# A change to a kernel

A Trainium2 kernel in Tile for eight cores. Each change is traced through the code before it is run; then its result is given, and at the end why.

## The inputs

From the reference program:

~~~python
kernel_name = 'mk_xattn_seq_d2_seqx_r4_e73dd4'
~~~

The reference program's inputs, by name, type and shape, before any split over the cores:

~~~text
x: bfloat16 [64, 128, 320]
ctx_768: bfloat16 [64, 128, 192]
L0_xattn_Wq: bfloat16 [320, 320]
L0_xattn_Wk: bfloat16 [192, 320]
L0_xattn_Wv: bfloat16 [192, 320]
L0_xattn_Wq_ca: bfloat16 [4, 320]
L0_xattn_Wk_ca: bfloat16 [192, 320]
L0_xattn_Wv_ca: bfloat16 [192, 320]
L0_xattn_Wout: bfloat16 [320, 320]
L0_xattn_b_out: bfloat16 [320]
L1_xattn_n1_g: bfloat16 [320]
L1_xattn_n1_b: bfloat16 [320]
L1_xattn_q1: bfloat16 [320, 320]
L1_xattn_k1: bfloat16 [320, 320]
L1_xattn_v1: bfloat16 [320, 320]
L1_xattn_o1_w: bfloat16 [320, 320]
L1_xattn_o1_b: bfloat16 [320]
L1_xattn_n2_g: bfloat16 [320]
L1_xattn_n2_b: bfloat16 [320]
L1_xattn_q2: bfloat16 [320, 320]
L1_xattn_k2: bfloat16 [192, 320]
L1_xattn_v2: bfloat16 [192, 320]
L1_xattn_o2_w: bfloat16 [320, 320]
L1_xattn_o2_b: bfloat16 [320]
L1_xattn_n3_g: bfloat16 [320]
L1_xattn_n3_b: bfloat16 [320]
L1_xattn_ff_w1: bfloat16 [320, 2560]
L1_xattn_ff_b1: bfloat16 [2560]
L1_xattn_ff_w2: bfloat16 [1280, 320]
L1_xattn_ff_b2: bfloat16 [320]
~~~

## The kernel

This version passes the check below.

~~~python
import concourse.bass as bass
import concourse.tile as tile
from concourse import mybir
from contextlib import ExitStack
F32 = mybir.dt.float32
BF = mybir.dt.bfloat16
AF = mybir.ActivationFunctionType
OP = mybir.AluOpType
AX = mybir.AxisListType
NB = 8
D = 320
DP = 384
C = 192
CP = 256
K3 = (0, 1, 2)
K2 = (0, 1)
SC0 = 40.0 ** -0.5
SC1 = 16.0 ** -0.5
RLO = 1e-30
RHI = 1e30
def input_shard_spec():
    ax = ("core_a", "core_b", "hbm")
    return {"x": (ax, None, None), "ctx_768": (ax, None, None)}
def kernel(tc: tile.TileContext, ins: dict, outs: list) -> None:
    nc = tc.nc
    out = outs[0]
    ins = {k: v[tuple(slice(None) for _ in v.shape)] for k, v in ins.items()}
    es = ExitStack()
    with es:
        cp = es.enter_context(tc.tile_pool(name="const", bufs=1))
        wp = es.enter_context(tc.tile_pool(name="work", bufs=2))
        att = ExitStack()
        ap_ = att.enter_context(tc.tile_pool(name="attc", bufs=1))
        ps = es.enter_context(tc.psum_pool(name="ps", bufs=1))
        def mm_ps(shape, dt=F32, name="mm"):
            return ps.tile(shape, dt, name=name, tag="mm", bufs=4)
        def ev(eng, o, i):
            if eng == "v":
                nc.vector.tensor_copy(out=o, in_=i)
            elif eng == "s":
                nc.scalar.copy(out=o, in_=i)
            else:
                nc.gpsimd.tensor_copy(out=o, in_=i)
        xg, cg = [], []
        for g in range(2):
            xg.append(ap_.tile([128, 4, DP], BF, name=f"x_in{g}"))
            cg.append(ap_.tile([128, 4, CP], BF, name=f"c_in{g}"))
        def load_act(g):
            nc.sync.dma_start(out=cg[g][:, :, 0:C], in_=ins["ctx_768"][4 * g : 4 * g + 4].rearrange("b s d -> s b d"))
            nc.scalar.dma_start(out=xg[g][:, :, 0:D], in_=ins["x"][4 * g : 4 * g + 4].rearrange("b s d -> s b d"))
        def alloc_w(name, rows, cols, pad=0, pool=None):
            return (pool or ap_).tile([128, (rows + 127) // 128, cols + pad], BF, name="w_" + name)
        def load_w(t, name, rows, cols, e0, e1):
            full = rows // 128
            src = ins[name]
            e0.dma_start(out=t[:, 0:full, 0:cols], in_=src[0 : full * 128, :].rearrange("(c p) n -> p c n", p=128))
            rem = rows - full * 128
            if rem:
                e1.dma_start(out=t[0:rem, full, 0:cols], in_=src[full * 128 : rows, :])
        wq = wp.tile([128, 3, DP], BF, name="w_wq", tag="bq")
        wk = wp.tile([128, 2, D], BF, name="w_wk", tag="bk")
        wv = alloc_w("wv", C, D)
        wqca = ap_.tile([4, DP], BF, name="wqca")
        wkca = alloc_w("wkca", C, D, 64)
        wvca = alloc_w("wvca", C, D, 64)
        wout = alloc_w("wout", D, D)
        q1 = alloc_w("q1", D, D, 64)
        k1 = alloc_w("k1", D, D, 64)
        v1 = alloc_w("v1", D, D)
        o1 = alloc_w("o1", D, D)
        q2 = alloc_w("q2", D, D, 64)
        k2 = alloc_w("k2", C, D, 64)
        v2 = alloc_w("v2", C, D)
        o2 = alloc_w("o2", D, D)
        w1 = alloc_w("w1", D, 2560, pool=cp)
        w2 = alloc_w("w2", 1280, D, pool=cp)
        vecs = cp.tile([6, DP], BF, name="vecs")
        b2bc = cp.tile([128, D], BF, name="b2bc")
        ident = cp.tile([128, 128], BF, name="ident")
        nc.gpsimd.memset(ident[:], 1.0)
        nc.gpsimd.affine_select(out=ident[:], in_=ident[:], pattern=[[-1, 128]], compare_op=OP.is_equal,
                                fill=0.0, base=0, channel_multiplier=1)
        nc.vector.memset(cg[0][:, :, C:CP], 0.0)
        nc.vector.memset(xg[0][:, :, D:DP], 0.0)
        nc.vector.memset(wk[64:128, 1, :], 0.0)
        nc.vector.memset(wq[64:128, 2, :], 0.0)
        nc.vector.memset(wqca[:, D:DP], 0.0)
        nc.vector.memset(cg[1][:, :, C:CP], 0.0)
        nc.vector.memset(xg[1][:, :, D:DP], 0.0)
        for t in (wv, wkca, wvca, k2, v2):
            nc.vector.memset(t[64:128, 1, :], 0.0)
        nc.vector.memset(wq[:, :, D:DP], 0.0)
        for t in (wkca, wvca):
            nc.vector.memset(t[:, :, D:DP], 0.0)
        for t in (wout, q1, k1, v1, o1, q2, o2, w1):
            nc.vector.memset(t[64:128, 2, :], 0.0)
        nc.vector.memset(vecs[:, D:DP], 0.0)
        load_act(0)
        load_w(wk, "L0_xattn_Wk", C, D, nc.sync, nc.sync)
        load_w(wq, "L0_xattn_Wq", D, D, nc.scalar, nc.scalar)
        nc.scalar.dma_start(out=wqca[:, 0:D], in_=ins["L0_xattn_Wq_ca"])
        load_w(wv, "L0_xattn_Wv", C, D, nc.sync, nc.sync)
        load_act(1)
        load_w(wkca, "L0_xattn_Wk_ca", C, D, nc.sync, nc.sync)
        load_w(wvca, "L0_xattn_Wv_ca", C, D, nc.sync, nc.sync)
        load_w(wout, "L0_xattn_Wout", D, D, nc.sync, nc.sync)
        load_w(q1, "L1_xattn_q1", D, D, nc.sync, nc.sync)
        load_w(k1, "L1_xattn_k1", D, D, nc.sync, nc.sync)
        load_w(v1, "L1_xattn_v1", D, D, nc.sync, nc.sync)
        load_w(o1, "L1_xattn_o1_w", D, D, nc.sync, nc.sync)
        load_w(k2, "L1_xattn_k2", C, D, nc.sync, nc.sync)
        load_w(v2, "L1_xattn_v2", C, D, nc.sync, nc.sync)
        load_w(q2, "L1_xattn_q2", D, D, nc.sync, nc.sync)
        load_w(o2, "L1_xattn_o2_w", D, D, nc.sync, nc.sync)
        load_w(w1, "L1_xattn_ff_w1", D, 2560, nc.sync, nc.sync)
        load_w(w2, "L1_xattn_ff_w2", 1280, D, nc.sync, nc.sync)
        def load_small():
            nc.gpsimd.dma_start(out=wout[64:65, 2, 0:D], in_=ins["L0_xattn_b_out"].unsqueeze(0))
            for i, n in enumerate(["n1_g", "n1_b", "n2_g", "n2_b", "n3_g", "n3_b"]):
                nc.gpsimd.dma_start(out=vecs[i : i + 1, 0:D], in_=ins["L1_xattn_" + n].unsqueeze(0))
            nc.gpsimd.dma_start(out=o1[64:65, 2, 0:D], in_=ins["L1_xattn_o1_b"].unsqueeze(0))
            nc.gpsimd.dma_start(out=o2[64:65, 2, 0:D], in_=ins["L1_xattn_o2_b"].unsqueeze(0))
            nc.gpsimd.dma_start(out=w1[64:65, 2, :], in_=ins["L1_xattn_ff_b1"].unsqueeze(0))
            nc.gpsimd.dma_start(out=b2bc[:], in_=ins["L1_xattn_ff_b2"].unsqueeze(0).to_broadcast([128, D]))
        neghalf = cp.tile([128, 4], F32, name="neghalf")
        nc.vector.memset(neghalf[:], -0.5)
        sel4 = ap_.tile([128, 4], BF, name="sel4")
        nc.gpsimd.memset(sel4[:], 1.0)
        nc.gpsimd.affine_select(out=sel4[:], in_=sel4[:], pattern=[[-1, 4]], compare_op=OP.is_equal,
                                fill=0.0, base=-124, channel_multiplier=1)
        rsel = ap_.tile([128, 4, 4, 8, 4], BF, name="rsel")
        nc.vector.memset(rsel[:], 0.0)
        for b in range(4):
            nc.vector.tensor_copy(out=rsel[:, b, b], in_=sel4[:].unsqueeze(1).to_broadcast([128, 8, 4]))
        hmask = ap_.tile([128, 8], F32, name="hmask")
        hm4 = ap_.tile([128, 8, 4], F32, name="hm4")
        nc.gpsimd.memset(hm4[:], 1.0)
        nc.gpsimd.affine_select(out=hm4[:], in_=hm4[:], pattern=[[-4, 8], [-32, 4]], compare_op=OP.is_ge,
                                fill=0.0, base=0, channel_multiplier=1)
        nc.gpsimd.affine_select(out=hm4[:], in_=hm4[:], pattern=[[4, 8], [32, 4]], compare_op=OP.is_ge,
                                fill=0.0, base=3, channel_multiplier=-1)
        nc.vector.tensor_reduce(out=hmask[:], in_=hm4[:], op=OP.add, axis=AX.X)
        hm = ap_.tile([128, 3, 8], F32, name="hm")
        nc.gpsimd.memset(hm[:], 1.0)
        nc.gpsimd.affine_select(out=hm[:], in_=hm[:], pattern=[[128, 3], [-40, 8]], compare_op=OP.is_ge,
                                fill=0.0, base=0, channel_multiplier=1)
        nc.gpsimd.affine_select(out=hm[:], in_=hm[:], pattern=[[-128, 3], [40, 8]], compare_op=OP.is_ge,
                                fill=0.0, base=39, channel_multiplier=-1)
        par4 = ap_.tile([128, 4], F32, name="par4")
        nc.gpsimd.memset(par4[:], 1.0)
        nc.gpsimd.affine_select(out=par4[:], in_=par4[:], pattern=[[-32, 4]], compare_op=OP.is_ge,
                                fill=0.0, base=0, channel_multiplier=1)
        nc.gpsimd.affine_select(out=par4[:], in_=par4[:], pattern=[[32, 4]], compare_op=OP.is_ge,
                                fill=0.0, base=15, channel_multiplier=-1)
        par = ap_.tile([128, 2], F32, name="par")
        nc.vector.tensor_reduce(out=par[:, 0:1], in_=par4[:], op=OP.add, axis=AX.X)
        nc.vector.tensor_scalar(out=par[:, 1:2], in0=par[:, 0:1], scalar1=-1.0, scalar2=1.0, op0=OP.mult, op1=OP.add)
        va0 = [ap_.tile([128, 4, 8, 41], BF, name=f"va0_{g}") for g in range(2)]
        xa = [ap_.tile([128, 4, 8, 41], BF, name=f"xa_{g}") for g in range(2)]
        va1 = [ap_.tile([128, 4, 20, 17], BF, name=f"va1_{g}") for g in range(2)]
        va2 = [ap_.tile([128, 4, 20, 17], BF, name=f"va2_{g}") for g in range(2)]
        vwm = [ap_.tile([128, 4, D], BF, name=f"vwm_{g}") for g in range(2)]
        gts = [ap_.tile([128, 128], BF, name=f"gt_{g}") for g in range(2)]
        abuf = [ap_.tile([128, 4, DP], BF, name=f"a_{g}") for g in range(2)]
        lnh = [cp.tile([128, 4, DP], BF, name=f"lnh_{g}") for g in range(2)]
        yb = [cp.tile([128, 4, D], F32, name=f"y_{g}") for g in range(2)]
        hTs = [cp.tile([128, 3, 512], BF, name=f"h3T{g}") for g in range(2)]
        rcs = cp.tile([128, 2, 4, 56], F32, name="rcs")
        ones = cp.tile([128, 128], BF, name="ones")
        nc.vector.memset(ones[:], 1.0)
        for g in range(2):
            nc.vector.memset(xa[g][:, :, :, 40:41], 1.0)
            nc.vector.memset(va0[g][:, :, :, 40:41], 1.0)
            nc.vector.memset(vwm[g][:], 0.0)
            for t in (abuf[g], lnh[g]):
                nc.vector.memset(t[:, :, D:DP], 0.0)
                nc.vector.memset(t[:, :, D : D + 1], 1.0)
            nc.vector.memset(va1[g][:, :, :, 16:17], 1.0)
            nc.vector.memset(va2[g][:, :, :, 16:17], 1.0)
        def t3():
            return wp.tile([128, 3, 512], BF, name="T", tag="T3", bufs=3)
        def tr_b(src, dst, b, n, eng):
            p = mm_ps([128, n, 128], BF)
            for c in range(n):
                nc.tensor.transpose(p[:, c, :], src[:, b, 128 * c : 128 * c + 128], ident[:])
            ev(eng, dst[:, :, 128 * b : 128 * b + 128], p[:])
        def proj_T(w, ks, lo, src):
            p = mm_ps([128, 512])
            for c in ks:
                nc.tensor.matmul(p[:], lhsT=w[:, c, lo : lo + 128], rhs=src[:, c, :], start=(c == 0), stop=(c == ks[-1]))
            return p
        def proj_v(w, ks, src, dst, nh, dh, b, eng):
            p = mm_ps([128, D])
            for c in ks:
                nc.tensor.matmul(p[:], lhsT=src[:, c, 128 * b : 128 * b + 128], rhs=w[:, c, 0:D],
                                 start=(c == 0), stop=(c == ks[-1]))
            ev(eng, dst[:, b, :, 0:dh], p[:].rearrange("p (h d) -> p h d", h=nh))
        def s_tile():
            return ps.tile([128, 512], F32, name="s", tag="s", bufs=4)
        exps = []
        def p_tile(long):
            return wp.tile([128, 512], BF, name="pT", tag="pM" if long else "pT", bufs=8 if long else 14)
        def exp_tile(s, nk, scale, long=False):
            t = p_tile(long)
            exps.append(nc.scalar.activation(out=t[0:nk, :], in_=s[0:nk, :], func=AF.Exp, scale=scale))
            return t
        def safe_tile(items, nk, scale, long=False):
            s = s_tile()
            for i, (q, k) in enumerate(items):
                nc.tensor.matmul(s[:, 128 * i : 128 * i + nk], lhsT=q, rhs=k, start=True, stop=True)
            sv = s[:].rearrange("p (i k) -> p i k", i=4)[:, :, 0:nk]
            mx = wp.tile([128, 4], F32, name="smx", tag="smx")
            nc.vector.tensor_reduce(out=mx[:], in_=sv, op=OP.max, axis=AX.X)
            d = wp.tile([128, 4, 128], F32, name="sd", tag="sd")
            nc.vector.tensor_tensor(out=d[:, :, 0:nk], in0=sv, in1=mx[:].unsqueeze(2).to_broadcast([128, 4, nk]),
                                    op=OP.subtract)
            e = wp.tile([128, 4, 128], BF, name="se", tag="se", bufs=1)
            nc.scalar.activation(out=e[:, :, 0:nk], in_=d[:, :, 0:nk], func=AF.Exp, scale=scale)
            p = mm_ps([128, 512], BF)
            for i in range(4):
                nc.tensor.transpose(p[0:nk, 128 * i : 128 * i + 128], e[:, i, 0:nk], ident[:])
            t = p_tile(long)
            nc.vector.tensor_copy(out=t[0:nk, :], in_=p[0:nk, :])
            return t
        def pv(slots, nk, va, b, nh, dh, dst, rc):
            o = ps.tile([128, nh, dh + 1], F32, name="pv", tag="mm", bufs=4)
            for h in range(nh):
                t, off = slots[(b, h)]
                nc.tensor.matmul(o[:, h, :], lhsT=t[0:nk, off : off + 128], rhs=va[0:nk, b, h, :], start=True, stop=True)
            nc.vector.reciprocal(out=rc, in_=o[:, :, dh])
            nc.vector.tensor_tensor(out=dst[:, b, 0:D].rearrange("p (h d) -> p h d", h=nh), in0=o[:, :, 0:dh],
                                    in1=rc.unsqueeze(2).to_broadcast([128, nh, dh]), op=OP.mult)
        def ln_b(g, b):
            y, h = yb[g][:, b, :], lnh[g]
            st = wp.tile([128, 6], F32, name="st", tag="st", bufs=8)
            mv = wp.tile([128, 2], F32, name="mv", tag="mv", bufs=8)
            rs = wp.tile([128, 1], F32, name="rs", tag="rs", bufs=8)
            nc.vector.bn_stats(out=st[:], in_=y)
            nc.vector.bn_aggr(out=mv[:], in_=st[:])
            ve = wp.tile([128, 1], F32, name="ve", tag="ve", bufs=8)
            nc.gpsimd.tensor_scalar(out=ve[:], in0=mv[:, 1:2], scalar1=1.0, scalar2=1e-5, op0=OP.mult, op1=OP.add)
            nc.gpsimd.tensor_tensor(out=rs[:], in0=ve[:], in1=neghalf[:, 0:1], op=OP.pow)
            nc.vector.tensor_scalar(out=h[:, b, 0:D], in0=y, scalar1=mv[:, 0:1], scalar2=rs[:, 0:1],
                                    op0=OP.subtract, op1=OP.mult)
        def ln3_tr(g, q):
            p = mm_ps([128, 3, 2, 128], BF)
            for e in range(2):
                for c in range(3):
                    nc.tensor.transpose(p[:, c, e, :], lnh[g][:, 2 * q + e, 128 * c : 128 * c + 128], ident[:])
            for c in range(3):
                dst = hTs[g][:, c, 256 * q : 256 * q + 256].rearrange("p (e s) -> p e s", e=2)
                if c == 1:
                    nc.vector.tensor_scalar(out=dst, in0=p[:, c], scalar1=gv[:, c, 4:5], scalar2=gv[:, c, 5:6],
                                            op0=OP.mult, op1=OP.add)
                else:
                    nc.scalar.activation(out=dst, in_=p[:, c], func=AF.Identity, scale=gv[:, c, 4:5], bias=gv[:, c, 5:6])
        def ln_tr(g, b):
            tr_b(lnh[g], hTs[g], b, 3, "s")
        def outproj_b(g, b, aT, w, resid, extra=None):
            p = mm_ps([128, D])
            for c in K3:
                nc.tensor.matmul(p[:], lhsT=aT[:, c, 128 * b : 128 * b + 128], rhs=w[:, c, 0:D],
                                 start=(c == 0), stop=(c == 2 and extra is None))
            if extra is not None:
                nc.tensor.matmul(p[:], lhsT=extra[0][:], rhs=extra[1][:, b, :], start=False, stop=True)
            nc.vector.tensor_tensor(out=yb[g][:, b, :], in0=p[:], in1=resid[:, b, 0:D], op=OP.add)
            ln_b(g, b)
        wqp = ap_.tile([128, 3, 8, 64], BF, name="wqp")
        wkp = ap_.tile([128, 2, 8, 64], BF, name="wkp")
        nc.gpsimd.memset(wkp[:, :, :, 40:64], 0.0)
        nc.gpsimd.memset(wqp[:, :, :, 40:64], 0.0)
        for c in K2:
            nc.vector.tensor_copy(out=wkp[:, c, :, 0:40], in_=wk[:, c, :].rearrange("p (h d) -> p h d", h=8))
        for c in K3:
            nc.vector.tensor_copy(out=wqp[:, c, :, 0:40], in_=wq[:, c, 0:D].rearrange("p (h d) -> p h d", h=8))
        wqpv = wqp[:].rearrange("p c h d -> p c (h d)")
        wkpv = wkp[:].rearrange("p c h d -> p c (h d)")
        wqcab = ap_.tile([128, 3, 4, 8, 4], BF, name="wqcab")
        wqT = ap_.tile([128, 3, DP], BF, name="wqT")
        def prep_l0():
            tp = mm_ps([128, 3, 4], BF)
            for c in K3:
                nc.tensor.transpose(tp[:, c, :], wqca[:, 128 * c : 128 * c + 128], ident[0:4, 0:4])
            for c in K3:
                nc.vector.tensor_tensor(out=wqcab[:, c],
                                        in0=tp[:, c, :].unsqueeze(1).unsqueeze(1).to_broadcast([128, 4, 8, 4]),
                                        in1=hm[:, c, :].unsqueeze(1).unsqueeze(3).to_broadcast([128, 4, 8, 4]), op=OP.mult)
            for c in K3:
                tp = mm_ps([128, DP], BF)
                for c2 in K3:
                    nc.tensor.transpose(tp[:, 128 * c2 : 128 * c2 + 128], wq[:, c2, 128 * c : 128 * c + 128], ident[:])
                ev("v", wqT[:, c, :], tp[:])
        gv = cp.tile([128, 3, 6], F32, name="gv")
        bcol = ap_.tile([128, 2, 3, 128], BF, name="bcol")
        def prep_vecs():
            nc.vector.memset(bcol[:], 0.0)
            tp = mm_ps([128, 3, 6], BF)
            for c in K3:
                nc.tensor.transpose(tp[:, c, :], vecs[:, 128 * c : 128 * c + 128], ident[0:6, 0:6])
            ev("v", gv[:], tp[:])
            nc.vector.memset(gv[64:65, 2, 4:5], 1.0)
            for i in range(2):
                ev("v", bcol[:, i, :, 64], tp[:, :, 2 * i + 1])
        def dup3(w, ks):
            for c in ks:
                nc.vector.tensor_copy(out=w[:, c, 320:384], in_=w[:, c, 256:320])
        def fold(w, li, n, bias=True, off=0):
            sl = slice(off, off + n)
            if bias:
                p = mm_ps([128, 512])
                for c in K3:
                    nc.tensor.matmul(p[:, 0:n], lhsT=bcol[:, li, c, :], rhs=w[:, c, sl], start=(c == 0),
                                     stop=(c == 2))
                ev("v", w[64:128, 2, sl], p[64:128, 0:n])
            for c in K3:
                r = 64 if c == 2 else 128
                nc.gpsimd.tensor_scalar(out=w[0:r, c, sl], in0=w[0:r, c, sl], scalar1=gv[0:r, c, 2 * li : 2 * li + 1],
                                        scalar2=0.0, op0=OP.mult, op1=OP.add)
        st0 = {}
        def l0_front(g, first=True):
            x, ct = xg[g], cg[g]
            ctxT = wp.tile([128, 2, 512], BF, name="ctxT", tag="T2")
            xT = t3()
            qT = wp.tile([128, 4, 512], BF, name="qT0", tag="bq")
            kT = wp.tile([128, 4, 512], BF, name="kT0", tag="bk")
            for b in range(4):
                tr_b(ct, ctxT, b, 2, "sv"[b % 2])
                tr_b(x, xT, b, 3, "vs"[b % 2])
                yield 0.6
            for b in range(4):
                nc.gpsimd.tensor_copy(out=xa[g][:, b, :, 0:40], in_=x[:, b, 0:D].rearrange("p (h d) -> p h d", h=8))
            casel = wp.tile([128, 4, 64, 2], BF, name="casel", tag="casel", bufs=1)
            nc.gpsimd.tensor_copy(out=casel[:], in_=ct[:, :, 0:C].rearrange("p b (k e) -> p b k e", e=3)[:, :, :, 0:2])
            nc.gpsimd.tensor_copy(out=casel[:, :, 63, 1:2], in_=ct[:, :, 191:192])
            if g == 0 and first:
                prep_l0()
                yield 1.0
            cap = mm_ps([128, 128])
            for b in range(4):
                nc.tensor.matmul(cap[:], lhsT=rsel[:, b].rearrange("p b h t -> p (b h t)"),
                                 rhs=casel[:, b].rearrange("p k e -> p (k e)"), start=(b == 0), stop=(b == 3))
            caexp = wp.tile([128, 8, 128], BF, name="caexp", tag="caexp")
            nc.vector.tensor_tensor(out=caexp[:], in0=cap[:].unsqueeze(1).to_broadcast([128, 8, 128]),
                                    in1=hmask[:].unsqueeze(2).to_broadcast([128, 8, 128]), op=OP.mult)
            gp = mm_ps([128, 512])
            for c in K3:
                nc.tensor.matmul(gp[:], lhsT=wqcab[:, c].rearrange("p b h t -> p (b h t)"), rhs=xT[:, c, :],
                                 start=(c == 0), stop=(c == 2))
            for b in range(4):
                ev("v", gts[g][32 * b : 32 * b + 32, :], gp[32 * b : 32 * b + 32, 128 * b : 128 * b + 128])
            yield 1.2
            for m in range(4):
                ev("v" if m % 2 else "s", kT[:, m, :], proj_T(wkpv, K2, 128 * m, ctxT)[:])
                ev("s" if m % 2 else "v", qT[:, m, :], proj_T(wqpv, K3, 128 * m, xT)[:])
                yield 1.4
            for b in range(4):
                proj_v(wv, K2, ctxT, va0[g], 8, 40, b, "vs"[b % 2])
                yield 0.35
            cax = ctxT[:].rearrange("p c (b s) -> p c b s", b=4)[:, :, :, 124:128]
            kb = wp.tile([128, 3, 4, 8, 4], BF, name="kb", tag="kb", bufs=1)
            vb = wp.tile([128, 3, 4, 8, 4], BF, name="vb", tag="vb", bufs=1)
            for w, dst in ((wkca, kb), (wvca, vb)):
                p = mm_ps([128, 3, 16])
                for m in K3:
                    for c in K2:
                        nc.tensor.matmul(p[:, m, :], lhsT=w[:, c, 128 * m : 128 * m + 128], rhs=cax[:, c],
                                         start=(c == 0), stop=(c == 1))
                for m in K3:
                    nc.vector.tensor_tensor(
                        out=dst[:, m],
                        in0=p[:, m, :].rearrange("p (b t) -> p b t", b=4).unsqueeze(2).to_broadcast([128, 4, 8, 4]),
                        in1=hm[:, m, :].unsqueeze(1).unsqueeze(3).to_broadcast([128, 4, 8, 4]), op=OP.mult)
                yield 0.4
            mp = mm_ps([128, 3, 128])
            for m in K3:
                for c in K3:
                    nc.tensor.matmul(mp[:, m, :], lhsT=wqT[:, c, 128 * m : 128 * m + 128],
                                     rhs=kb[:, c].rearrange("p b h t -> p (b h t)"), start=(c == 0), stop=(c == 2))
            msb = wp.tile([128, 3, 128], BF, name="msb", tag="msb")
            ev("v", msb[:], mp[:])
            vp = mm_ps([128, D])
            for c in K3:
                nc.tensor.matmul(vp[:], lhsT=vb[:, c].rearrange("p b h t -> p (b h t)"), rhs=wout[:, c, :],
                                 start=(c == 0), stop=(c == 2))
            for b in range(4):
                ev("v", vwm[g][32 * b : 32 * b + 32, b, :], vp[32 * b : 32 * b + 32, :])
            yield 1.0
            st0[g] = (ctxT, qT, kT, caexp, msb)
        def l0_attn(g, safe=False):
            _, qT, kT, caexp, msb = st0[g]
            a1, a0 = lnh[g], abuf[g]
            a1T, a0T = t3(), t3()
            ca, sl0 = {}, {}
            def ca_round(hh):
                sl = [] if safe else [s_tile() for _ in range(4)]
                for b, s in enumerate(sl):
                    nc.tensor.matmul(s[:], lhsT=gts[g][32 * b : 32 * b + 32, :],
                                     rhs=caexp[32 * b : 32 * b + 32, 4 * hh : 4 * hh + 4, :].rearrange("p h k -> p (h k)"),
                                     start=True, stop=True)
                for b in range(4):
                    if safe:
                        rows = slice(32 * b, 32 * b + 32)
                        t = safe_tile([(caexp[rows, 4 * hh + k, :], gts[g][rows, :]) for k in range(4)], 128, SC0)
                    else:
                        t = exp_tile(sl[b], 128, SC0)
                    for k in range(4):
                        ca[(b, 4 * hh + k)] = (t, 128 * k)
            def scores(b):
                if not safe:
                    sl = [s_tile(), s_tile()]
                    for k in range(4):
                        for j in range(2):
                            nc.tensor.matmul(sl[j][0:124, 128 * k : 128 * k + 128],
                                             lhsT=kT[64 * j : 64 * j + 64, k, 128 * b : 128 * b + 124],
                                             rhs=qT[64 * j : 64 * j + 64, k, 128 * b : 128 * b + 128], start=True, stop=True)
                for j in range(2):
                    if safe:
                        rows = slice(64 * j, 64 * j + 64)
                        t = safe_tile([(qT[rows, k, 128 * b : 128 * b + 128], kT[rows, k, 128 * b : 128 * b + 124])
                                       for k in range(4)], 124, SC0)
                    else:
                        t = exp_tile(sl[j], 124, SC0)
                    for k in range(4):
                        sl0[(b, 2 * k + j)] = (t, 128 * k)
            ca_round(0)
            yield 0.6
            ca_round(1)
            yield 0.6
            for i in range(11):
                if i < 4:
                    scores(i)
                if 1 <= i <= 4:
                    tr_b(a1, a1T, i - 1, 3, "s")
                yield 0.7
                if i < 4:
                    pv(ca, 128, xa[g], i, 8, 40, a1, rcs[:, g, i, 0:8])
                if 2 <= i <= 5:
                    tr_b(a0, a0T, i - 2, 3, "s")
                yield 0.6
                if 1 <= i <= 4:
                    pv(sl0, 124, va0[g], i - 1, 8, 40, a0, rcs[:, g, i - 1, 8:16])
                if i == 5:
                    s3 = mm_ps([128, 128])
                    for b in range(4):
                        for c in K3:
                            nc.tensor.matmul(s3[:, 32 * b : 32 * b + 32], lhsT=a1T[:, c, 128 * b : 128 * b + 128],
                                             rhs=msb[:, c, 32 * b : 32 * b + 32], start=(c == 0), stop=(c == 2))
                    mx = wp.tile([128, 32], F32, name="mx3", tag="mx3")
                    s3v = s3[:].rearrange("p (n t) -> p n t", t=4)
                    nc.vector.tensor_reduce(out=mx[:], in_=s3v, op=OP.max, axis=AX.X)
                    e3 = wp.tile([128, 32, 4], F32, name="e3", tag="e3")
                    nc.vector.tensor_tensor(out=e3[:], in0=s3v, in1=mx[:].unsqueeze(2).to_broadcast([128, 32, 4]),
                                            op=OP.subtract)
                    nc.scalar.activation(out=e3[:], in_=e3[:], func=AF.Exp, scale=SC0)
                    sm = wp.tile([128, 32], F32, name="sm3", tag="sm3")
                    nc.vector.tensor_reduce(out=sm[:], in_=e3[:], op=OP.add, axis=AX.X)
                    nc.vector.reciprocal(out=sm[:], in_=sm[:])
                    p3 = wp.tile([128, 128], BF, name="p3", tag="p3")
                    nc.vector.tensor_tensor(out=p3[:].rearrange("p (n t) -> p n t", t=4), in0=e3[:],
                                            in1=sm[:].unsqueeze(2).to_broadcast([128, 32, 4]), op=OP.mult)
                if i == 6:
                    tp3 = mm_ps([128, 128], BF)
                    nc.tensor.transpose(tp3[:], p3[:], ident[:])
                    p3T = wp.tile([128, 128], BF, name="p3T", tag="p3T")
                    ev("v", p3T[:], tp3[:])
                if 6 <= i <= 9:
                    outproj_b(g, i - 6, a0T, wout, xg[g], extra=(p3T, vwm[g]))
                if 7 <= i <= 10:
                    ln_tr(g, i - 7)
                yield 0.6
        def l1_attn(g, wq_, wk_, wv_, wo_, ctx, va, ro, safe=False):
            hT = hTs[g]
            kin, ks = (st0[g][0], K2) if ctx else (hT, K3)
            qm = wp.tile([128, 2, 3, 4, 128], BF, name="qm", tag="bq")
            kt = wp.tile([128, 3, 512], BF, name="kt", tag="bk")
            def qproj(m):
                p = proj_T(wq_, K3, 128 * m, hT)
                pv4 = p[:].rearrange("p (b s) -> p b s", b=4)
                nc.scalar.mul(out=qm[:, 0, m], in_=pv4, mul=par[:, 0:1])
                nc.vector.tensor_scalar(out=qm[:, 1, m], in0=pv4, scalar1=par[:, 1:2], scalar2=None, op0=OP.mult)
            def kproj(m):
                ev("s", kt[:, m, :], proj_T(wk_, ks, 128 * m, kin)[:])
            def vproj(b):
                proj_v(wv_, ks, kin, va, 20, 16, b, "vs"[b % 2])
            if ctx:
                for m in (2, 0, 1):
                    kproj(m)
                    yield 0.6
                for b in range(4):
                    vproj(b)
                    yield 0.4
                for m in (2, 0, 1):
                    qproj(m)
                    yield 0.8
            else:
                for m in (2, 0, 1):
                    qproj(m)
                    yield 0.8
                    kproj(m)
                    yield 0.8
                for b in range(4):
                    vproj(b)
                    yield 0.5
            slots = {}
            def round_(items, long=False):
                sl = [] if safe else [s_tile() for _ in range(4)]
                for i in range(0 if safe else 2):
                    for j in range(4):
                        b, m = items[j][i]
                        nc.tensor.matmul(sl[j][:, 256 * i : 256 * i + 256],
                                         lhsT=kt[32 * j : 32 * j + 32, m, 128 * b : 128 * b + 128],
                                         rhs=qm[32 * j : 32 * j + 32, :, m, b, :],
                                         start=True, stop=True)
                for j in range(4):
                    if safe:
                        rows = slice(32 * j, 32 * j + 32)
                        t = safe_tile([(qm[rows, e, m, b, :], kt[rows, m, 128 * b : 128 * b + 128])
                                       for b, m in items[j] for e in range(2)], 128, SC1, long)
                    else:
                        t = exp_tile(sl[j], 128, SC1, long)
                    for i in range(2):
                        b, m = items[j][i]
                        hb = 8 * m + 2 * (j if m < 2 else j % 2)
                        slots[(b, hb)] = (t, 256 * i)
                        slots[(b, hb + 1)] = (t, 256 * i + 128)
            round_([[(0, 2), (1, 2)], [(0, 2), (1, 2)], [(2, 2), (3, 2)], [(2, 2), (3, 2)]], long=True)
            yield 1.0
            a = abuf[g]
            aT = t3()
            for i in range(7):
                if i < 4:
                    round_([[(i, 0), (i, 1)] for _ in range(4)])
                if 2 <= i <= 5:
                    tr_b(a, aT, i - 2, 3, "v")
                yield 0.8
                if 1 <= i <= 4:
                    pv(slots, 128, va, i - 1, 20, 16, a, rcs[:, g, i - 1, ro : ro + 20])
                yield 0.6
                if 2 <= i <= 5:
                    outproj_b(g, i - 2, aT, wo_, yb[g])
                if ctx:
                    if i in (4, 6):
                        ln3_tr(g, i // 2 - 2)
                elif 3 <= i <= 6:
                    ln_tr(g, i - 3)
                yield 0.9
        def chain(g, safe=False):
            yield from l0_front(g, first=not safe)
            yield from l0_attn(g, safe)
            yield from l1_attn(g, q1, k1, v1, o1, False, va1[g], 16, safe)
            yield from l1_attn(g, q2, k2, v2, o2, True, va2[g], 36, safe)
        def prep1():
            load_small()
            prep_vecs()
            yield 1.0
            dup3(k1, K3)
            dup3(q1, K3)
            for w in (q1, v1):
                fold(w, 0, w.shape[2])
                yield 1.0
            fold(k1, 0, DP, bias=False)
            yield 1.0
        def prep2():
            dup3(q2, K3)
            dup3(k2, K2)
            fold(q2, 1, DP)
            yield 1.0
        def weave(gens):
            live = [list(x) for x in gens]
            while live:
                cur = min(live, key=lambda x: x[0])
                try:
                    cur[0] += next(cur[1])
                except StopIteration:
                    live.remove(cur)
        weave([(0.0, chain(0)), (8.0, chain(1)), (9.0, prep1()), (14.0, prep2())])
        def ff_tiles():
            return [wp.tile([128, 512], BF, name="ff", tag="ff", bufs=10) for _ in range(10)]
        def ff1(g, lo, hi, f, after=()):
            hT, n = hTs[g], hi - lo
            for m in range(10):
                pg = s_tile()
                for c in K3:
                    nc.tensor.matmul(pg[:, 0:n], lhsT=w1[:, c, 1280 + 128 * m : 1408 + 128 * m], rhs=hT[:, c, lo:hi],
                                     start=(c == 0), stop=(c == 2))
                gl = wp.tile([128, 512], F32, name="gl", tag="sd")
                act = nc.scalar.activation(out=gl[:, 0:n], in_=pg[:, 0:n], func=AF.Gelu)
                for e in after:
                    tc.add_manual_dep(act.ins, e.ins.name,
                                      mybir.DependencyInfo(mybir.DependencyClass.NoSync, mybir.DependencyReason.DATA),
                                      reason="one activation table after the other")
                pa = s_tile()
                for c in K3:
                    nc.tensor.matmul(pa[:, 0:n], lhsT=w1[:, c, 128 * m : 128 * m + 128], rhs=hT[:, c, lo:hi],
                                     start=(c == 0), stop=(c == 2))
                nc.vector.tensor_tensor(out=f[m][:, lo:hi], in0=pa[:, 0:n], in1=gl[:, 0:n], op=OP.mult)
        f0 = ff_tiles()
        ff1(0, 0, 512, f0, after=exps[-8:])
        cnt = cp.tile([128, 2], F32, name="cnt")
        cntb = cp.tile([128, 2], BF, name="cntb")
        tot = ps.tile([128, 1], F32, name="tot", tag="mm", bufs=4)
        for g in range(2):
            r = rcs[:, g].rearrange("p b h -> p (b h)")
            ok = wp.tile([128, 224], F32, name="ok", tag="ok", bufs=1)
            nc.vector.tensor_scalar(out=ok[:], in0=r, scalar1=RLO, scalar2=None, op0=OP.is_ge)
            nc.vector.scalar_tensor_tensor(out=ok[:], in0=r, scalar=RHI, in1=ok[:], op0=OP.is_le, op1=OP.mult)
            nc.vector.tensor_reduce(out=cnt[:, g : g + 1], in_=ok[:], op=OP.add, axis=AX.X)
            nc.vector.tensor_copy(out=cntb[:, g : g + 1], in_=cnt[:, g : g + 1])
            nc.tensor.matmul(tot[:], lhsT=ones[:], rhs=cntb[:, g : g + 1], start=(g == 0), stop=(g == 1))
        badi = cp.tile([1, 1], mybir.dt.int32, name="badi")
        nc.vector.tensor_scalar(out=badi[:], in0=tot[0:1, :], scalar1=128.0 * 448.0, scalar2=None, op0=OP.is_lt)
        bad = nc.values_load(badi[0:1, 0:1], min_val=0, max_val=1)
        with tc.If(bad > 0, preferred_fallthrough_block=False):
            for g in range(2):
                for _ in chain(g, safe=True):
                    pass
            ff1(0, 0, 512, f0)
        att.close()
        fp = es.enter_context(tc.tile_pool(name="ffp", bufs=1))
        res = fp.tile([128, NB, D], BF, name="res")
        pieces = [(0, 2), (2, 4), (4, 6), (6, 7), (7, 8)]
        every = [fp.tile([128, 8, hi - lo, D], BF, name=f"every{lo}") for lo, hi in pieces]
        outv = out[:, :, :].rearrange("(r b) s d -> b s r d", b=NB)
        for g in range(2):
            for b in range(4):
                nc.gpsimd.tensor_tensor(out=yb[g][:, b, :], in0=yb[g][:, b, :], in1=b2bc[:], op=OP.add)
        with tc.collective(replica_groups=[list(range(8))], shared_outs=[e[:] for e in every], sems=len(pieces)) as cc:
            def ff2(i, f):
                g, b = divmod(i, 4)
                p = mm_ps([128, D])
                for m in range(10):
                    nc.tensor.matmul(p[:], lhsT=f[m][:, 128 * b : 128 * b + 128], rhs=w2[:, m, :],
                                     start=(m == 0), stop=(m == 9))
                nc.vector.tensor_tensor(out=res[:, i, :], in0=p[:], in1=yb[g][:, b, :], op=OP.add)
                for k, (lo, hi) in enumerate(pieces):
                    if i == hi - 1:
                        inc = cc.remote_dma_broadcast_einops(
                            every[k][:].rearrange("p r b d -> p r (b d)"),
                            res[:, lo:hi, :].rearrange("p b d -> p (b d)"),
                            remote_sem=cc.sems[k], repeat="R p f -> S p R f")
                        cc.wait_inc(cc.sems[k], inc, acquire=[every[k][:]])
                        for j in range(lo, hi):
                            nc.sync.dma_start(out=outv[j], in_=every[k][:, :, j - lo, :])
            for b in range(4):
                ff2(b, f0)
            f1 = ff_tiles()
            for q in range(2):
                ff1(1, 256 * q, 256 * q + 256, f1)
                for b in range(2):
                    ff2(4 + 2 * q + b, f1)
~~~

## The check

Each version is built for the chip and then run in the instruction-level simulator with its race detector on. The run must end, and the outputs must be finite and agree with the reference within bounds. A version can fail by a data race, a semaphore race, a deadlock, NaN or inf, wrong values, a read of memory that it has not written, or a refusal by the build. The simulator fills memory that was never written with NaN and refuses most reads of bytes that still belong to an earlier tile. Tile gives a tile its slot at its first write; tiles of one tag take their slots in the order in which the code first writes them, while other ready work may be reordered; a deadlock over slots is found when the kernel is built.

## Change 1, to the kernel above

~~~diff
--- before.py
+++ after.py
@@ -196,37 +196,38 @@
                                  start=(c == 0), stop=(c == ks[-1]))
             ev(eng, dst[:, b, :, 0:dh], p[:].rearrange("p (h d) -> p h d", h=nh))
         def s_tile():
-            return ps.tile([128, 512], F32, name="s", tag="s", bufs=4)
+            return ps.tile([128, 4, 512], F32, name="s", tag="s", bufs=1)
         exps = []
         def p_tile(long):
-            return wp.tile([128, 512], BF, name="pT", tag="pM" if long else "pT", bufs=8 if long else 14)
+            return wp.tile([128, 4, 512], BF, name="pT", tag="pM" if long else "pT", bufs=2 if long else 3)
         def exp_tile(s, nk, scale, long=False):
             t = p_tile(long)
-            exps.append(nc.scalar.activation(out=t[0:nk, :], in_=s[0:nk, :], func=AF.Exp, scale=scale))
+            exps.append(nc.scalar.activation(out=t[0:nk], in_=s[0:nk], func=AF.Exp, scale=scale))
             return t
-        def safe_tile(items, nk, scale, long=False):
-            s = s_tile()
-            for i, (q, k) in enumerate(items):
-                nc.tensor.matmul(s[:, 128 * i : 128 * i + nk], lhsT=q, rhs=k, start=True, stop=True)
-            sv = s[:].rearrange("p (i k) -> p i k", i=4)[:, :, 0:nk]
-            mx = wp.tile([128, 4], F32, name="smx", tag="smx")
-            nc.vector.tensor_reduce(out=mx[:], in_=sv, op=OP.max, axis=AX.X)
-            d = wp.tile([128, 4, 128], F32, name="sd", tag="sd")
-            nc.vector.tensor_tensor(out=d[:, :, 0:nk], in0=sv, in1=mx[:].unsqueeze(2).to_broadcast([128, 4, nk]),
-                                    op=OP.subtract)
-            e = wp.tile([128, 4, 128], BF, name="se", tag="se", bufs=1)
-            nc.scalar.activation(out=e[:, :, 0:nk], in_=d[:, :, 0:nk], func=AF.Exp, scale=scale)
-            p = mm_ps([128, 512], BF)
-            for i in range(4):
-                nc.tensor.transpose(p[0:nk, 128 * i : 128 * i + 128], e[:, i, 0:nk], ident[:])
+        def safe_tile(groups, nk, scale, long=False):
             t = p_tile(long)
-            nc.vector.tensor_copy(out=t[0:nk, :], in_=p[0:nk, :])
+            for j, items in enumerate(groups):
+                s = mm_ps([128, 512])
+                for i, (q, k) in enumerate(items):
+                    nc.tensor.matmul(s[:, 128 * i : 128 * i + nk], lhsT=q, rhs=k, start=True, stop=True)
+                sv = s[:].rearrange("p (i k) -> p i k", i=4)[:, :, 0:nk]
+                mx = wp.tile([128, 4], F32, name="smx", tag="smx")
+                nc.vector.tensor_reduce(out=mx[:], in_=sv, op=OP.max, axis=AX.X)
+                d = wp.tile([128, 4, 128], F32, name="sd", tag="sd")
+                nc.vector.tensor_tensor(out=d[:, :, 0:nk], in0=sv, in1=mx[:].unsqueeze(2).to_broadcast([128, 4, nk]),
+                                        op=OP.subtract)
+                e = wp.tile([128, 4, 128], BF, name="se", tag="se", bufs=1)
+                nc.scalar.activation(out=e[:, :, 0:nk], in_=d[:, :, 0:nk], func=AF.Exp, scale=scale)
+                p = mm_ps([128, 512], BF)
+                for i in range(4):
+                    nc.tensor.transpose(p[0:nk, 128 * i : 128 * i + 128], e[:, i, 0:nk], ident[:])
+                nc.vector.tensor_copy(out=t[0:nk, j, :], in_=p[0:nk, :])
             return t
         def pv(slots, nk, va, b, nh, dh, dst, rc):
             o = ps.tile([128, nh, dh + 1], F32, name="pv", tag="mm", bufs=4)
             for h in range(nh):
-                t, off = slots[(b, h)]
-                nc.tensor.matmul(o[:, h, :], lhsT=t[0:nk, off : off + 128], rhs=va[0:nk, b, h, :], start=True, stop=True)
+                t, j, off = slots[(b, h)]
+                nc.tensor.matmul(o[:, h, :], lhsT=t[0:nk, j, off : off + 128], rhs=va[0:nk, b, h, :], start=True, stop=True)
             nc.vector.reciprocal(out=rc, in_=o[:, :, dh])
             nc.vector.tensor_tensor(out=dst[:, b, 0:D].rearrange("p (h d) -> p h d", h=nh), in0=o[:, :, 0:dh],
                                     in1=rc.unsqueeze(2).to_broadcast([128, nh, dh]), op=OP.mult)
@@ -392,43 +393,47 @@
             a1T, a0T = t3(), t3()
             ca, sl0 = {}, {}
             def ca_round(hh):
-                sl = [] if safe else [s_tile() for _ in range(4)]
-                for b, s in enumerate(sl):
-                    nc.tensor.matmul(s[:], lhsT=gts[g][32 * b : 32 * b + 32, :],
-                                     rhs=caexp[32 * b : 32 * b + 32, 4 * hh : 4 * hh + 4, :].rearrange("p h k -> p (h k)"),
-                                     start=True, stop=True)
+                rows = [slice(32 * b, 32 * b + 32) for b in range(4)]
+                if safe:
+                    t = safe_tile([[(caexp[r, 4 * hh + k, :], gts[g][r, :]) for k in range(4)] for r in rows], 128, SC0)
+                else:
+                    s = s_tile()
+                    for b, r in enumerate(rows):
+                        nc.tensor.matmul(s[:, b, :], lhsT=gts[g][r, :],
+                                         rhs=caexp[r, 4 * hh : 4 * hh + 4, :].rearrange("p h k -> p (h k)"),
+                                         start=True, stop=True)
+                    t = exp_tile(s, 128, SC0)
                 for b in range(4):
-                    if safe:
-                        rows = slice(32 * b, 32 * b + 32)
-                        t = safe_tile([(caexp[rows, 4 * hh + k, :], gts[g][rows, :]) for k in range(4)], 128, SC0)
-                    else:
-                        t = exp_tile(sl[b], 128, SC0)
                     for k in range(4):
-                        ca[(b, 4 * hh + k)] = (t, 128 * k)
-            def scores(b):
-                if not safe:
-                    sl = [s_tile(), s_tile()]
-                    for k in range(4):
-                        for j in range(2):
-                            nc.tensor.matmul(sl[j][0:124, 128 * k : 128 * k + 128],
-                                             lhsT=kT[64 * j : 64 * j + 64, k, 128 * b : 128 * b + 124],
-                                             rhs=qT[64 * j : 64 * j + 64, k, 128 * b : 128 * b + 128], start=True, stop=True)
-                for j in range(2):
-                    if safe:
-                        rows = slice(64 * j, 64 * j + 64)
-                        t = safe_tile([(qT[rows, k, 128 * b : 128 * b + 128], kT[rows, k, 128 * b : 128 * b + 124])
-                                       for k in range(4)], 124, SC0)
-                    else:
-                        t = exp_tile(sl[j], 124, SC0)
-                    for k in range(4):
-                        sl0[(b, 2 * k + j)] = (t, 128 * k)
+                        ca[(b, 4 * hh + k)] = (t, b, 128 * k)
+            def scores(q):
+                def op(e, j, k):
+                    cols = slice(128 * (2 * q + e), 128 * (2 * q + e) + 128)
+                    keys = slice(128 * (2 * q + e), 128 * (2 * q + e) + 124)
+                    rows = slice(64 * j, 64 * j + 64)
+                    return qT[rows, k, cols], kT[rows, k, keys]
+                if safe:
+                    t = safe_tile([[op(e, j, k) for k in range(4)] for e in range(2) for j in range(2)], 124, SC0)
+                else:
+                    s = s_tile()
+                    for e in range(2):
+                        for k in range(4):
+                            for j in range(2):
+                                qq, kk = op(e, j, k)
+                                nc.tensor.matmul(s[0:124, 2 * e + j, 128 * k : 128 * k + 128], lhsT=kk, rhs=qq,
+                                                 start=True, stop=True)
+                    t = exp_tile(s, 124, SC0)
+                for e in range(2):
+                    for j in range(2):
+                        for k in range(4):
+                            sl0[(2 * q + e, 2 * k + j)] = (t, 2 * e + j, 128 * k)
             ca_round(0)
             yield 0.6
             ca_round(1)
             yield 0.6
             for i in range(11):
-                if i < 4:
-                    scores(i)
+                if i in (0, 2):
+                    scores(i // 2)
                 if 1 <= i <= 4:
                     tr_b(a1, a1T, i - 1, 3, "s")
                 yield 0.7
@@ -503,26 +508,24 @@
                     yield 0.5
             slots = {}
             def round_(items, long=False):
-                sl = [] if safe else [s_tile() for _ in range(4)]
-                for i in range(0 if safe else 2):
-                    for j in range(4):
-                        b, m = items[j][i]
-                        nc.tensor.matmul(sl[j][:, 256 * i : 256 * i + 256],
-                                         lhsT=kt[32 * j : 32 * j + 32, m, 128 * b : 128 * b + 128],
-                                         rhs=qm[32 * j : 32 * j + 32, :, m, b, :],
-                                         start=True, stop=True)
+                if safe:
+                    t = safe_tile([[(qm[32 * j : 32 * j + 32, e, m, b, :], kt[32 * j : 32 * j + 32, m, 128 * b : 128 * b + 128])
+                                    for b, m in items[j] for e in range(2)] for j in range(4)], 128, SC1, long)
+                else:
+                    s = s_tile()
+                    for i in range(2):
+                        for j in range(4):
+                            b, m = items[j][i]
+                            nc.tensor.matmul(s[:, j, 256 * i : 256 * i + 256],
+                                             lhsT=kt[32 * j : 32 * j + 32, m, 128 * b : 128 * b + 128],
+                                             rhs=qm[32 * j : 32 * j + 32, :, m, b, :], start=True, stop=True)
+                    t = exp_tile(s, 128, SC1, long)
                 for j in range(4):
-                    if safe:
-                        rows = slice(32 * j, 32 * j + 32)
-                        t = safe_tile([(qm[rows, e, m, b, :], kt[rows, m, 128 * b : 128 * b + 128])
-                                       for b, m in items[j] for e in range(2)], 128, SC1, long)
-                    else:
-                        t = exp_tile(sl[j], 128, SC1, long)
                     for i in range(2):
                         b, m = items[j][i]
                         hb = 8 * m + 2 * (j if m < 2 else j % 2)
-                        slots[(b, hb)] = (t, 256 * i)
-                        slots[(b, hb + 1)] = (t, 256 * i + 128)
+                        slots[(b, hb)] = (t, j, 256 * i)
+                        slots[(b, hb + 1)] = (t, j, 256 * i + 128)
             round_([[(0, 2), (1, 2)], [(0, 2), (1, 2)], [(2, 2), (3, 2)], [(2, 2), (3, 2)]], long=True)
             yield 1.0
             a = abuf[g]
@@ -579,7 +582,7 @@
         def ff1(g, lo, hi, f, after=()):
             hT, n = hTs[g], hi - lo
             for m in range(10):
-                pg = s_tile()
+                pg = mm_ps([128, 512])
                 for c in K3:
                     nc.tensor.matmul(pg[:, 0:n], lhsT=w1[:, c, 1280 + 128 * m : 1408 + 128 * m], rhs=hT[:, c, lo:hi],
                                      start=(c == 0), stop=(c == 2))
@@ -589,13 +592,13 @@
                     tc.add_manual_dep(act.ins, e.ins.name,
                                       mybir.DependencyInfo(mybir.DependencyClass.NoSync, mybir.DependencyReason.DATA),
                                       reason="one activation table after the other")
-                pa = s_tile()
+                pa = mm_ps([128, 512])
                 for c in K3:
                     nc.tensor.matmul(pa[:, 0:n], lhsT=w1[:, c, 128 * m : 128 * m + 128], rhs=hT[:, c, lo:hi],
                                      start=(c == 0), stop=(c == 2))
                 nc.vector.tensor_tensor(out=f[m][:, lo:hi], in0=pa[:, 0:n], in1=gl[:, 0:n], op=OP.mult)
         f0 = ff_tiles()
-        ff1(0, 0, 512, f0, after=exps[-8:])
+        ff1(0, 0, 512, f0, after=exps[-3:])
         cnt = cp.tile([128, 2], F32, name="cnt")
         cntb = cp.tile([128, 2], BF, name="cntb")
         tot = ps.tile([128, 1], F32, name="tot", tag="mm", bufs=4)
~~~

### Trace

1. The hunks, in order.
- `s_tile` becomes one `[128, 4, 512]` F32 tile, tag "s", bufs 1. `p_tile` becomes `[128, 4, 512]` BF: "pM" bufs 2, "pT" bufs 3.
- `exp_tile` does one activation over four banks.
- `safe_tile` takes four groups, puts its scores in "mm" tiles and fills one `t[0:nk, j, :]` per group.
- `pv` unpacks `(t, j, off)`.
- `ca_round` makes one tile per half. `scores(q)` covers two batches and is called at i = 0 and 2.
- `round_` makes one tile per call.
- `ff1` takes pg and pa from "mm". The manual dependency uses `exps[-3:]`.

2. Space. A [4, 512] F32 tile is 8 KiB per partition, so four banks at bufs 1. "mm" has four tiles of at most one bank each. That is 8 banks, as before. "pT" is 3 × 4 KiB = 12 KiB against 14 KiB, and "pM" is 2 × 4 = 8 KiB against 8. Nothing grows.

3. Is one activation over `s[0:nk]` legal? It reads 2048 elements per partition from PSUM and writes bf16 in SBUF. The Trainium skill's ScalarE page gives a PSUM free-size limit of 4K, and SBUF may take bf16. Each matmul still writes 512 fp32 or fewer, inside one bank. For `scores`, rows 124..127 are neither written nor read (`nk` = 124, and `pv` reads `t[0:nk...]`).

4. Do different row tiles share a bank? In `ca_round`, row group b writes `s[:, b, :]`, bank b. In `scores`, half j writes index 2e+j, so j = 0 has banks 0 and 2 and j = 1 has banks 1 and 3. In `round_`, row group j writes bank j. Every bank has one row tile, so this closes.

5. Indices. `sl0[(2q+e, 2k+j)] = (t, 2e+j, 128k)`: batch 3, head 5 is q=1, e=1, j=1, k=2, so index 3 and offset 256, which is where `s[0:124, 2*e+j, 128*k...]` put it. `ca` uses index b and offset 128k, and `slots` uses index j and offset 256i. The safe groups are ordered e outer, j inner, giving 2e+j; the `round_` items run b,m outer and e inner, giving 256i+128e. All agree.

6. "pT" slots in the fast path. Per chain the order is C0, C1 (the two ca halves), S0, S1, then R0..R3 twice. `pv(ca, ..., i)` for every i up to 3 reads both C tiles, so they live until i = 3. S0 serves batches 0 and 1, so it lives until `pv(sl0, ..., 1)` at i = 2. `scores(1)` is coded at the top of i = 2, where C0, C1 and S0 hold all three slots. Does S1 hang? Its matmuls fill s and its exp waits, but it holds no "mm" slot. The "mm" tiles coded after it (transpose of a1 batch 1, `pv(ca,2)`, transpose of a0 batch 0, `pv(sl0,1)`) do not need S1, so they can be scheduled past it, and S0 is released.

7. Does weaving break that? Chain 0 runs `ca_round(0)` at 13.4, S0 at 14.6, S1 at 18.4, `pv(sl0,1)` at 19.7, `pv(ca,3)` at 21.0 and `pv(sl0,3)` at 23.5. Chain 1 is 7.0 later: C0 at 20.4, C1 at 21.0, S0 at 21.6, `pv(sl0,0)` at 24.8, S1 at 25.4. Chain 1's C0 waits for chain 0's `pv(ca,3)`; no "mm" tile before that needs it. Its S0 waits for chain 0's `pv(sl0,3)` at 23.5, before 24.8. Its S1 waits for its own `pv(sl0,1)` at 26.7, and chain 0's "mm" tiles in between (s3, tp3, outproj) need no "pT" tile. In L1 chain 0's R tiles are at 43.3, 45.6, 47.9, 50.2 and chain 1's at 50.3 onward; at most three are live with a releasable one. "pM" needs two at most. The fast path schedules.

8. The safe path, under `tc.If(bad > 0...)`, is scheduled at build whether or not it is taken at run time. Chains run one after the other there. `ca_round(0)`, `ca_round(1)` and `scores(0)` give C0, C1, S0 in the three slots, and each is obtained while a slot is free. Earlier tiles have their last readers coded before the If.

9. Now `scores(1)` safe at i = 2. `t = p_tile(long)` gets its slot at its first write, `nc.vector.tensor_copy(out=t[0:nk, j, :], in_=p[0:nk, :])` with j = 0. That copy must wait for C0, C1 or S0 to be released. Their last readers are `pv(ca,3)` (i = 3) and `pv(sl0,1)` (end of i = 2), both coded later, and each needs an "mm" tile for `o`.

10. What stands in front of those in the "mm" order? Four rounds of `s = mm_ps([128, 512])` and `p = mm_ps([128, 512], BF)`. Take the four "mm" slots:
- j = 0: s0 is taken, and released after the subtract. p0 is transposed, and its copy waits on t. One slot is stuck.
- j = 1: s1 passes, p1 is stuck. Two.
- j = 2: s2 takes a remaining slot and frees it, p2 is stuck. Three.
- j = 3: s3 uses the last slot and frees it after d, p3 takes it and is stuck. Four.

11. Can anything escape? "se" at bufs 1 is released by the transposes, and smx and sd rotate, so p0..p3 all do get written. The next "mm" tile is `tr_b(a1, a1T, 1, ...)`, then `pv(ca,2)`, the a0 transpose, `pv(sl0,1)`. None has a slot until some p is copied out. Every copy needs t's slot, which needs `pv(sl0,1)` or `pv(ca,3)`. The cycle is closed. Writing order within the tag keeps `pv(sl0,1)` from overtaking p0..p3.

12. Did the previous form have this cycle? There C held 8 tiles and scores held 2 per batch. At i = 2 that is 8 + 2 + 2 = 12 of 14, so no copy had to wait on a later `pv`. The new count of four live tiles against three slots is what makes the difference.

13. Remaining places. `ff1` with pg and pa in "mm": pg is freed by Gelu and pa by the product, so there is no cycle. The Gelu waits for three late exps, all earlier in code. `exps` is filled only by the fast path before use, with one exp per tile.

14. Weighing: operands, banks, indices and the fast path hold. The safe branch runs out of "pT" slots at `scores(1)` while its four `p` tiles hold every "mm" slot, and this follows from code order on every schedule. The forecast is a slot deadlock found at build.

Verdict before the run: it deadlocks (chance of passing: 4 in 100).

### Result

The version deadlocked.

~~~text
concourse.bass_interp.DeadlockException: Deadlock detected!
Tile pT_2981 (needed by I-2998, InstTensorCopy from kernel.py::224) is waiting for a slot of tag 'pT' (without tag= or offset=, a tile's tag is its name) of pool 'work' (bufs=3); all of that tag's slots are held by pT_2736, pT_2805, pT_2874.
Tile mm_3050 (needed by I-3051, InstMatmult from kernel.py::185) is waiting for a slot of tag 'mm' (without tag= or offset=, a tile's tag is its name) of pool 'ps' (bufs=4); all of that tag's slots are held by mm_2993, mm_3010, mm_3027, mm_3044.
If the tiles on a line above must be live at the same time, raise bufs= for their tag or give some of them another tag.
Core 0, ins I-3052, InstMatmult from kernel.py::185 deadlocked waiting for instruction I-3051, InstMatmult from kernel.py::185 to start in instruction I-3052
Core 0, ins I-3053, InstMatmult from kernel.py::185 deadlocked waiting for instruction I-3052, InstMatmult from kernel.py::185 to start in instruction I-3053
Core 0, ins I-3054, InstTensorCopy from kernel.py::41 deadlocked waiting for instruction I-3053, InstMatmult from kernel.py::185 to complete in instruction I-3054
Core 0, ins I-3054, InstTensorCopy from kernel.py::41 deadlocked waiting for instruction I-3052, InstMatmult from kernel.py::185 to complete in instruction I-3054
Core 0, ins I-3056, InstMatmult from kernel.py::230 deadlocked waiting for instruction I-3051, InstMatmult from kernel.py::185 to start in instruction I-3056
Core 0, ins I-3057, InstMatmult from kernel.py::230 deadlocked waiting for instruction I-3056, InstMatmult from kernel.py::230 to start in instruction I-3057
Core 0, ins I-3057, InstMatmult from kernel.py::230 deadlocked waiting for instruction I-3051, InstMatmult from kernel.py::185 to start in instruction I-3057
Core 0, ins I-3058, InstMatmult from kernel.py::230 deadlocked waiting for instruction I-3056, InstMatmult from /
~~~

## Trying a fix

Steps 9 to 11 found this: `pT_2981` is the `t` of the safe `scores(1)`, `pT_2736`, `pT_2805` and `pT_2874` are C0, C1 and S0, and `mm_2993` to `mm_3044` are the four `p` tiles. The repair must have a slot released in code before `scores(1)`.

~~~diff
--- before.py
+++ after.py
@@ -433,6 +433,6 @@
             yield 0.6
             for i in range(11):
-                if i in (0, 2):
-                    scores(i // 2)
+                if i in (0, 3):
+                    scores(i // 3)
                 if 1 <= i <= 4:
                     tr_b(a1, a1T, i - 1, 3, "s")
~~~

`pv(sl0, ..., 1)` ends i = 2 and frees S0, so `scores(1)` at i = 3 finds a slot; its first reader, `pv(sl0, ..., 2)`, comes later in i = 3. No memory is added. The woven order is the risk: chain 0 now writes S1 at 20.3, just before chain 1's C0 at 20.4, and chain 1's S0 still waits only until 23.5, before its reader at 24.8. The L1 rounds keep their order. A second, hidden fault is possible but looks unlikely. Chance of passing: 88 in 100.

The patched version passed the check.

The run confirms that three "pT" slots serve both paths once `scores(1)` stands at i = 3, though the patched version was not run on a chip. The patch cures the fault and keeps the merged tiles and all slot counts. It codes the second score matmuls one iteration later, in the fast path too. The try's sentence that the repair "must have a slot released in code before `scores(1)`" is too strict: as the message says, a larger `bufs=` or another tag can also end the wait.

## Why change 1 failed

The rule that decides the case is the slot order stated with the check: tiles of one tag are first written in code order, so a `pv` cannot pass the `p` tiles coded before it in "mm". The safe branch is ordered at build time, taken or not. Before the change these lines were protected by 14 "pT" slots, which let every `p` be copied out without waiting for a later `pv`.

On a chip. The build stops while the instructions are being ordered, so no program exists and nothing reaches a chip.

The trace in hindsight. Steps 9 to 11 decided it. Step 12 says "The new count of four live tiles against three slots is what makes the difference". Against the previous form that is true, for its `p` was an "mm" tile too, and the patched version takes the fourth live tile away. The count closes the cycle only together with steps 10 and 11, where the waiting `p` tiles fill the tag that the releasing `pv` needs.

The "8 + 2 + 2 = 12 of 14" of step 12 is false, though its conclusion holds. Each old C tile held one batch, so `pv(ca, ..., 0)` and `pv(ca, ..., 1)` had released four of the eight before i = 2, and `pv(sl0, ..., 0)` had released batch 0's two score tiles. With those of batches 1 and 2 that leaves 4 + 2 + 2 = 8 live, and the most at any point of `l0_attn` was 10. A merged C tile holds all four batches, so it lives until `pv(ca, ..., 3)`.

Step 7 also places `tp3` and outproj of chain 0 before 26.7. By the yields they come at 27.3. They need no "pT" tile, so nothing turns on it.

The message shows no stall in the woven chains, as steps 6 and 7 concluded. The patched version keeps three "pT" slots there too, with `scores(1)` one iteration later.

To carry over. When tiles are merged and a tag's slots shrink, count the live tiles at each first write, in a branch that may not run too. If one must wait for a later reader, check which other tag's slots the tiles waiting to fill it hold, and whether that reader needs that tag.
